# A change to a kernel

A Trainium2 kernel in raw Bass. Each change is traced through the code before it is run; then its result is given, and at the end why.

## The inputs

From the reference program:

~~~python
kernel_name = 'mk_vit_tower_cls_d2_tok_img1024_r4_776dd8'
~~~

The reference program's inputs, by name, type and shape:

~~~text
x: float32 [16, 3, 256, 256]
cls_tok: float32 [1, 1, 256]
L0_tok_learnable_weights: float32 [3]
L0_attn_Wq: float32 [256, 256]
L0_attn_Wk: float32 [256, 64]
L0_attn_Wv: float32 [256, 64]
L0_attn_Wo: float32 [256, 256]
L0_ffn_router_w: float32 [256, 4]
L0_ffn_router_b: float32 [4]
L0_ffn_w1: float32 [4, 256, 1024]
L0_ffn_w3: float32 [4, 256, 1024]
L0_ffn_w2: float32 [4, 1024, 256]
L1_attn_W_kqv: float32 [256, 768]
L1_attn_b_kqv: float32 [768]
L1_attn_W_proj: float32 [256, 256]
L1_attn_b_proj: float32 [256]
L1_attn_slopes: float32 [16]
L1_ffn_w_gate: float32 [1024, 256]
L1_ffn_w_up: float32 [1024, 256]
L1_ffn_w_down: float32 [256, 1024]
~~~

## The kernel

This version passes the check below. Parts that the changes do not touch are left out, as marked.

~~~python
import itertools
from contextlib import ExitStack
import numpy as np
import concourse.bass as bass
from concourse import mybir
ALU = mybir.AluOpType
ACT = mybir.ActivationFunctionType
AX = mybir.AxisListType
F32 = mybir.dt.float32
F16 = mybir.dt.float16
BF16 = mybir.dt.bfloat16
P = 128
B, CH, HW = 16, 3, 256
D = HW
NT = 2 * B + 1
CLS = 2 * B
NTOK = NT * P
PAD = 4
WP = HW + 2 * PAD
# ... lines 20 to 25 stand in the diff
        step(it * 2, 0, False)
        step(it * 2 + 1, 1, False)
    for n in range(2 * pairs, count):
        step(n, n % 2, n == count - 1)
class Scope:
    def __init__(self, nc, ctx, stage):
        self.nc, self.ctx, self.stage, self.sems = nc, ctx, stage, []
    def sb(self, name, shape, dt):
        return self.ctx.enter_context(self.nc.sbuf_tensor(f"{self.stage}_{name}", shape, dt))
    def ps(self, name, shape, dt=F32):
        return self.ctx.enter_context(self.nc.psum_tensor(f"{self.stage}_{name}", shape, dt))
    def sem(self, name):
        sem = self.ctx.enter_context(self.nc.semaphore(f"{self.stage}_{name}"))
        self.sems.append(sem)
        return sem
    def block(self):
        self.ctx.callback(self.clear)
        return self.ctx.enter_context(self.nc.Block())
    def clear(self):
        with self.nc.Block() as block:
            @block.sync
# ... lines 47 to 85 stand in the diff
        pads = s.sem("pads_zeroed")
        rows_zero = s.sem("expert_rows_zeroed")
# ... lines 88 to 350 stand in the diff
        self.MEAN = s.sb("MEAN", [P, NT], F32)
        self.DIFF = s.sb("DIFF", [P, NT], F32)
        self.VAR = s.sb("VAR", [P, NT], F32)
        self.STD = s.sb("STD", [P, NT], F32)
        self.RSTD = s.sb("RSTD", [P, NT], F32)
        self.stat = s.sem("stat_step")
        self.std = s.sem("std_ready")
    def vector(self, nc, dve):
        ST, MEAN, DIFF, VAR, stat = self.ST, self.MEAN, self.DIFF, self.VAR, self.stat
        nc.vector.tensor_tensor(MEAN[:], ST[:, :, 1], ST[:, :, 4], ALU.add)
        nc.vector.tensor_tensor(DIFF[:], ST[:, :, 1], ST[:, :, 4], ALU.subtract)
        nc.vector.tensor_tensor(VAR[:], ST[:, :, 2], ST[:, :, 5], ALU.add).then_inc(stat, 1)
# ... lines 363 to 369 left out
        nc.vector.reciprocal(self.RSTD[:], self.STD[:]).then_inc(stat, 1)
        dve.wait_ge(stat, 4)
    def scalar(self, nc, act):
        act.wait_ge(self.stat, 3)
        nc.scalar.activation(self.STD[:], self.VAR[:], ACT.Sqrt).then_inc(self.std, 1)
# ... lines 375 to 382 left out
KEY = HW
# ... lines 384 to 413 left out
        for bank in self.place[use]:
# ... lines 415 to 423 left out
def after(eng, sem, count):
    if not isinstance(count, int) or count > 0:
        eng.wait_ge(sem, count)
def image_steps(step, first=None):
# ... lines 428 to 433 left out
def attention(nc, stage, H, ST, w, wo, sel_q, sel_k, ident, blockdiag, stack_q, stack_k, rope=None, alibi=None):
# ... lines 435 to 449 left out
    with ExitStack() as ctx:
# ... lines 451 to 459 left out
        RAWO = s.sb("RAWO", [P, 2, D], F32)
        WH, WL = s.sb("WH", [P, 2, NCOL], F16), s.sb("WL", [P, 2, NCOL], F16)
        WOH, WOL = s.sb("WOH", [P, 2, D], F16), s.sb("WOL", [P, 2, D], F16)
        SELK = s.sb("SELK", [KR, 2, 4, P], F16)
# ... lines 464 to 467 left out
        MBD = s.sb("MBD", [P, NH, VW], F32)
# ... lines 469 to 511 left out
        consts = [(SELK[:], sel_k), (MBD[:], blockdiag), (RAWO[:], wo.rearrange("(k p) f -> p k f", p=P))]
# ... lines 513 to 540 left out
        c_in = s.sem("const_in")
# ... lines 542 to 623 left out
        def _(sp):
            for dst, src in firsts_:
                sp.dma_start(dst, src).then_inc(f_in, 16)
            for dst, src in consts:
                sp.dma_start(dst, src).then_inc(c_in, 16)
            if causal:
                sp.wait_ge(k_zero, 1)
                sp.wait_ge(bias_step, 6)
                for par in range(2):
                    for row, part in enumerate((AH, AL)):
                        a = 64 * par + 48 + row
                        sp.dma_start(AUG[a:a + 1, :, :], part[:, par, :]).then_inc(aug_in, 16)
# ... lines 636 to 639 left out
            def cls_values(m, par):
                after(sp, vbd, m - 1)
                sp.dma_start(VCB[:, par], VCD[m:m + 1, :].broadcast_to([P, NV])).then_inc(vcb[par], 16)
# ... lines 643 to 646 left out
            def query_stack(m, buf):
# ... lines 648 to 650 left out
                for src, blocks, ready in ((RH, (0, 1), rh), (RL, (2,), rl)):
                    sp.wait_ge(ready, m + 1)
                    for u in range(2):
                        rows = slice(64 * u, 64 * u + 64)
                        for b in blocks:
                            a = 64 * u + b * HD
                            if causal:
                                sp.dma_start(QS[a:a + HD, buf], src[rows]).then_inc(qs, 16)
# ... lines 659 to 672 left out
            def step(n):
                if alive(n):
                    max_rows(n, n % 3)
                if n == -2:
                    cls_values_out()
                if alive(n + 1):
                    cls_values(n + 1, (n + 1) % 2)
                if alive(n + 2):
                    query_stack(n + 2, (n + 2) % 3)
                    key_stack(n + 2, (n + 2) % 3)
            image_steps(step)
        @block.gpsimd
        def _(pool):
# ... lines 686 to 722 left out
            def add_bias(m):
# ... lines 724 to 726 left out
                two = slice(m * 2, m * 2 + 2)
# ... lines 728 to 758 left out
            def first(n):
# ... lines 760 to 786 left out
        def _(act):
# ... lines 788 to 858 left out
            def first(n):
# ... lines 860 to 920 left out
        def _(pe):
# ... lines 922 to 929 left out
            def weights(c, width):
# ... lines 931 to 1020 left out
            def half(h, rows):
# ... lines 1022 to 1243 left out
            def first(n):
# ... lines 1245 to 1254 left out
        def _(dve):
# ... lines 1256 to 1358 left out
            def score_max(m, u):
# ... lines 1360 to 1365 left out
                if causal and c == 0:
                    first, src = 4 * g, slot[:].rearrange("p a (h t) -> p a h t", t=P)
                else:
                    first, src = 2 * g, slot[:].rearrange("p a (h t) -> p a h t", t=KEY)
                out = MX[:, c].rearrange("p (u q) -> p u q", u=2)[:, :, first:first + (4 if causal and c == 0 else 2)]
                nc.vector.tensor_reduce(out, src, AX.X, ALU.max).then_inc(mx, 1)
            def part(a):
# ... lines 1373 to 1421 left out
            def add_out(m):
# ... lines 1423 to 1427 left out
                two = slice(m * 2, m * 2 + 2)
# ... lines 1429 to 1432 left out
            def first(n):
# ... lines 1434 to 1530 left out
def experts(nc, H, ST, XS, ident, router_w, router_b, w1, w3, w2, moe_sq, moe_rows):
    with ExitStack() as ctx:
# ... lines 1533 to 1560 left out
        M = s.sb("M", [P, NT, E4], F32)
        SUMS = s.sb("SUMS", [P, 2, 32 + NT, E4], F32)
# ... lines 1563 to 1578 left out
        c_in = s.sem("const_in")
# ... lines 1580 to 1616 left out
        def halves(m):
            e, kind = m // 3, m % 3
            return [a[:, e * 2048:(e + 1) * 2048] for a in ((W1H, W1L), (W3H, W3L), (W2H, W2L))[kind]]
# ... lines 1620 to 1640 left out
            def step(j, par):
                if not isinstance(j, int) or j + 2 < NBLK:
                    sp.wait_ge(xt, j + 1)
                    load(j + 2, par)
                if not isinstance(j, int) or j >= 1:
                    store(j - 1, 1 - par)
# ... lines 1647 to 1668 left out
        def _(act):
# ... lines 1670 to 1688 left out
            def high(j, par, fp):
                act.wait_ge(prod, j * 4 + fp + 1)
                if fp == 0 and (not isinstance(j, int) or j >= 2):
                    act.wait_ge(yf, j - 1)
                nc.scalar.activation(GH[:, par, 2 * fp:2 * fp + 2], GF[:, fp % 2].rearrange("p (f t) -> p f t", f=2), ACT.Copy).then_inc(gh, 1)
# ... lines 1694 to 1699 left out
            def step(j, par):
                silu(j, 0)
                if not isinstance(j, int) or j + 1 < NBLK:
                    x_high(j + 1, 1 - par)
                silu(j, 1)
                high(j, par, 0)
                silu(j, 2)
                high(j, par, 1)
                silu(j, 3)
                high(j, par, 2)
                if not isinstance(j, int) or j >= 1:
                    y_copy(j - 1, 1 - par)
                high(j, par, 3)
# ... lines 1713 to 1778 left out
            def step(j, par):
                e = expert(j)
                before = not isinstance(j, int) or j >= 1
                if before:
                    e1 = expert(j - 1)
                pe.wait_ge(xl, j + 1)
                up(j, par, 0, e)
                if not isinstance(j, int) or j + 1 < NBLK:
                    turn(j + 1, 1 - par)
                up(j, par, 1, e)
                if before:
                    down(j - 1, 1 - par, 0, e1)
                up(j, par, 2, e)
                if before:
                    down(j - 1, 1 - par, 1, e1)
                up(j, par, 3, e)
# ... lines 1795 to 1799 left out
        def _(dve):
# ... lines 1801 to 1867 left out
            dve.sem_inc(slots, 1)
# ... lines 1869 to 1872 left out
            dve.sem_inc(table, 1)
            for m in range(NM):
                hi, lo = halves(m)
                dve.wait_ge(wh, m + 1)
                nc.vector.scalar_tensor_tensor(out=lo, in0=RAW[:, m % 2], scalar=WS, in1=hi, op0=ALU.mult, op1=ALU.subtract).then_inc(wl, 1)
            def x_low(j, par):
                dve.wait_ge(xh, j + 1)
                nc.vector.tensor_tensor(XTL[:, par], PT[:], XTH[:, par], ALU.subtract).then_inc(xl, 1)
# ... lines 1881 to 1886 left out
            def low(j, par, fp):
                dve.wait_ge(gh, j * 4 + fp + 1)
                nc.vector.tensor_tensor(GL[:, par, 2 * fp:2 * fp + 2], GF[:, fp % 2].rearrange("p (f t) -> p f t", f=2), GH[:, par, 2 * fp:2 * fp + 2], ALU.subtract).then_inc(gl, 1)
            x_low(0, 0)
            def step(j, par):
                product(j, 0)
                if not isinstance(j, int) or j + 1 < NBLK:
                    x_low(j + 1, 1 - par)
                product(j, 1)
                low(j, par, 0)
                product(j, 2)
                low(j, par, 1)
                product(j, 3)
                low(j, par, 2)
                low(j, par, 3)
# ... lines 1902 to 1911 left out
def bit_ffn(nc, H, ST, wg, wu, wd, ident):
    with ExitStack() as ctx:
# ... lines 1914 to 1917 left out
        ONES = s.sb("ONES", [P, P], F32)
# ... lines 1919 to 1925 left out
        XS = s.sb("XS", [P, NT], F32)
# ... lines 1927 to 1949 left out
        wq = s.sem("weight_step")
# ... lines 1951 to 1982 left out
        def after(eng, sem, count):
            if not isinstance(count, int) or count > 0:
                eng.wait_ge(sem, count)
# ... lines 1986 to 1991 left out
        def _(pool):
            pool.memset(ONES[:], 1.0).then_inc(ones, 1)
# ... lines 1994 to 1997 left out
            def x_integers(t, par):
                pool.wait_ge(xr, t + 1)
                after(pool, xp, t - 1)
                pool.tensor_tensor(XI[:, par], XR[:, par], MAG[:].broadcast_to([P, D]), ALU.subtract).then_inc(xi, 1)
            def u_integers(t, par):
                pool.wait_ge(ur, t + 1)
                after(pool, up_, t - 1)
                pool.tensor_tensor(UI[:, par], UR[:, par], MAG[:].broadcast_to([P, F]), ALU.subtract).then_inc(ui, 1)
            def step(k, odd):
                if live(k - 1):
                    u_integers(k - 1, (odd + 1) % 2)
                if live(k + 2):
                    x_integers(k + 2, odd % 2)
# ... lines 2011 to 2014 left out
        def _(act):
            st.scalar(nc, act)
            for m in range(3):
# ... lines 2018 to 2020 left out
                nc.scalar.activation(UR[:].rearrange("p a f -> p (a f)"), RAW[:, m], ACT.Abs, accum_out=WSUM[:, m:m + 1]).then_inc(ws, 1)
            act.wait_ge(ws, 3)
            act.wait_ge(wq, 2)
            for m in range(3):
                nc.scalar.activation(RAW[:, m], RAW[:, m], ACT.Copy, scale=WINV[:, m:m + 1], bias=MAGIC).then_inc(wr, 1)
            def x_round(t, par):
                after(act, xi, t - 1)
                nc.scalar.activation(XR[:, par], XA[:, t], ACT.Copy, scale=XS[:, bass.ds(t, 1)], bias=MAGIC).then_inc(xr, 1)
            def turn_x(t, par):
                act.wait_ge(xp, t + 1)
                after(act, up, t - 1)
                nc.scalar.activation(XT[:, par], PX[:], ACT.Copy).then_inc(xt, 1)
            def step(k, odd):
                par, other = odd % 2, (odd + 1) % 2
                if live(k):
                    act.wait_ge(gate, k + 1)
                    after(act, u, k)
                    nc.scalar.activation(SG[:], PG[:].rearrange("p a f -> p (a f)"), ACT.Silu, scale=XG[:, 0, bass.ds(k, 1)]).then_inc(sg, 1)
                if live(k - 1):
                    act.wait_ge(q2, 5 * (k - 1) + 4)
                    after(act, ui, k - 2)
                    nc.scalar.activation(UR[:, other], U[:, other], ACT.Copy, scale=Q2[:, other, 3:4], bias=MAGIC).then_inc(ur, 1)
                if live(k - 2):
                    act.wait_ge(up_, k - 1)
                    after(act, yf, k - 3)
                    nc.scalar.activation(UT[:, par], PT[:], ACT.Copy).then_inc(ut, 1)
                if live(k + 1):
                    turn_x(k + 1, other)
                if live(k + 2):
                    x_round(k + 2, par)
# ... lines 2051 to 2056 left out
        def _(pe):
            pe.wait_ge(ones, 1)
            pe.wait_ge(ws, 3)
            nc.tensor.matmul(PM[:, 0:3], ONES[:], WSUM[:, 0:3], start=True, stop=True).then_inc(wtot, 1)
# ... lines 2061 to 2087 left out
            def step(k, odd):
                par, other = odd % 2, (odd + 1) % 2
                if live(k):
                    gate_up(k, par)
                if live(k - 3):
                    down(k - 3, other)
                if live(k - 2):
                    turn_u(k - 2, par)
                if live(k + 1):
                    turn_x(k + 1, other)
# ... lines 2098 to 2101 left out
        def _(dve):
# ... lines 2103 to 2118 left out
            nc.vector.tensor_reduce(XM[:], XA[:], AX.X, ALU.max, apply_absolute_value=True).then_inc(q1, 1)
# ... lines 2120 to 2122 left out
            nc.vector.reciprocal(XS[:], XM[:]).then_inc(q1, 1)
# ... lines 2124 to 2127 left out
            nc.vector.tensor_scalar(XS[:], XS[:], 127.0, None, ALU.mult).then_inc(q1, 1)
# ... lines 2129 to 2132 left out
            def product(t, par):
# ... lines 2134 to 2136 left out
                nc.vector.scalar_tensor_tensor(out=U[:, par], in0=PU[:].rearrange("p a f -> p (a f)"), scalar=XG[:, 1, bass.ds(t, 1)], in1=SG[:],
                                               op0=ALU.mult, op1=ALU.mult).then_inc(u, 1)
                dve.wait_ge(u, t + 1)
                nc.vector.tensor_reduce(Q2[:, par, 0:1], U[:, par], AX.X, ALU.max, apply_absolute_value=True).then_inc(q2, 1)
# ... lines 2141 to 2143 left out
                nc.vector.reciprocal(Q2[:, par, 2:3], Q2[:, par, 1:2]).then_inc(q2, 1)
                dve.wait_ge(q2, 5 * t + 3)
                nc.vector.tensor_scalar(Q2[:, par, 3:4], Q2[:, par, 2:3], 127.0, None, ALU.mult).then_inc(q2, 1)
                nc.vector.tensor_scalar(WORTH[:, bass.ds(t, 1)], Q2[:, par, 1:2], WMEAN[:, 2:3], None, ALU.mult).then_inc(q2, 1)
            def step(k, odd):
                if live(k):
                    product(k, odd % 2)
                if live(k - 3):
                    t = k - 3
                    dve.wait_ge(q2, 5 * t + 5)
# ... lines 2154 to 2166 stand in the diff
                  alibi=(slopes, positions, b_at1, b_cols, bo_at1, masks))
        bit_ffn(nc, H, ST, wg, wu, wd, ident)
        store(nc, H, out)
def store(nc, H, out):
    with ExitStack() as ctx:
        s = Scope(nc, ctx, "out")
        out_done = s.sem("out_done")
        block = s.block()
        @block.sync
        def _(sp):
            sp.dma_start(out[:, 0, :], H[0:B, CLS, :]).then_inc(out_done, 16)
# ... lines 2178 to 2190 stand in the diff
def rope_order():
    c, par, d, p = np.meshgrid(np.arange(2), np.arange(2), np.arange(HD // 2), np.arange(NPAIR), indexing="ij")
    return ((2 * p + par) * HD + 2 * d + c).reshape(-1)
def pair_rows():
# ... lines 2195 to 2203 stand in the diff
    def select(rows_in, high, low):
        m = np.zeros((rows_in, 2, 4, P), np.float16)
        for i in range(4):
            for par in range(2):
                for d in range(HD):
                    src = d * 4 + i if rows_in < P else par * 64 + d * 4 + i
                    for blk in high:
                        m[src, 0, i, 64 * par + blk * HD + d] = 1
                    for blk in low:
                        m[src, 1, i, 64 * par + blk * HD + d] = 1
        return m
    c["sel_q"] = np.zeros((P, 2, 2, NPAIR, P), np.float16)
    for half, par, d, p in itertools.product(range(2), range(2), range(HD // 2), range(NPAIR)):
        for a, blocks in enumerate(((0, 1), (2,))):
            for blk in blocks:
                c["sel_q"][par * 64 + d * 8 + p, a, half, p, 64 * par + blk * HD + 8 * half + d] = 1
    c["sel_k0"] = select(4 * HD, (0, 2), (1,))
    c["sel_k1"] = select(P, (0, 2), (1,))
# ... lines 2222 to 2235 left out
    for par in range(2):
# ... lines 2237 to 2267 left out
    vit_tower(nc, out=out, **aps)
    r = run_bass_kernel_spmd(nc, [arrays], core_ids=[0])
    return r.results[0]["out"]
~~~

## The check

Each version is built for the chip and then run in the instruction-level simulator with its race detector on. The run must end, and the outputs must be finite and agree with the reference within bounds. A version can fail by a data race, a semaphore race, a deadlock, NaN or inf, wrong values, a read of memory that it has not written, or a refusal by the build. The simulator fills memory that was never written with NaN and refuses most reads of bytes that still belong to an earlier tile. The race detector takes semaphore waits and drains, with what follows from them, as order. Queue order serves between TensorE's matmuls and transposes, except in the row-tile case below; on another engine it does not order a compute instruction's write after an earlier compute instruction's read, whatever the distance. It also counts as data races, when nothing orders them, two engines on one PSUM bank and 32-partition quadrant, reads included; two matmuls from different row tiles of one tiling mode into one bank and quadrant; and two Pool instructions in which different Q7 cores both read or both write the same 16 partitions, the cores being counted from each operand's start partition. A wait on an engine's compute instruction covers its earlier compute instructions. Most reads of SBUF or PSUM bytes last written under another tensor's name are refused, padding included.

## Change 1, to the kernel above

~~~diff
--- before.py
+++ after.py
@@ -20,6 +20,9 @@
 EPS = 1e-5
 STEPS = B
 CR = 16
+F_LAP, F_SEVEN, F_LEFT, F_RIGHT, F_DIFF2, F_ONE = 0, 1, 2, 4, 6, 7
+_DIFF, _SMOOTH = (1, 0, -1), (1, 2, 1)
+FILTERS = ((1, -4, 1), (1,) * 7, _SMOOTH, _DIFF, tuple(-t for t in _SMOOTH), _DIFF, tuple(2 * t for t in _DIFF), (1,))
 def run_steps(eng, step, count=STEPS):
     pairs = (count - 1) // 2
     with eng.Fori(0, pairs) as it:
@@ -47,39 +50,36 @@
             def _(sp):
                 for sem in self.sems:
                     sp.sem_clear(sem)
-def tokenizer(nc, H, ST, XS, x, cls_tok, learn, c16, cd, cw):
+def tokenizer(nc, H, ST, XS, x, cls_tok, learn, bands, less, cw):
     with ExitStack() as ctx:
         s = Scope(nc, ctx, "tok")
         X = s.sb("X", [P, B, CH, 2, HW], F32)
-        C16 = s.sb("C16", [P, 10, P], F16)
-        CD = s.sb("CD", [P, 6, P], F16)
+        BAND = s.sb("BAND", [P, 2, len(FILTERS), HW], F16)
+        LESS = s.sb("LESS", [P, P], F16)
         CW = s.sb("CW", [P, 2, HW], F32)
-        M = s.sb("M", [P, 6, 2, WP], F32)
+        M = s.sb("M", [P, 6, 2, HW], F32)
         MH = s.sb("MH", [P, 6, 2, WP], F16)
         ML = s.sb("ML", [P, 6, 2, WP], F16)
-        S1 = s.sb("S1", [P, 2, WP], F32)
-        U4 = s.sb("U4", [P, 2, WP], F32)
-        T3 = H[:, 24:28, :].rearrange("p (j c) w -> p j c w", c=2)
-        U7 = H[:, 28:32, :].rearrange("p (j c) w -> p j c w", c=2)
-        T3H, T3L, U7H, U7L = (H[:, 6 * i:6 * i + 6, :].bitcast(F16).rearrange("p j (c w) -> p j c w", c=2) for i in range(4))
-        GX2 = s.sb("GX2", [P, 2, 512], F32)
-        GY2 = s.sb("GY2", [P, 2, 512], F32)
-        DV = s.sb("DV", [P, 2, 2, HW], F32)
-        DW = s.sb("DW", [P, 2, 2, HW], F32)
+        VH = s.sb("VH", [P, 2, 2, HW], F16)
+        VL = s.sb("VL", [P, 2, 2, HW], F16)
+        G2 = s.sb("G2", [P, 2, 2, 2, HW], F32)
+        DW = s.sb("DW", [P, 512], F32)
         SUMS = s.sb("SUMS", [P, 3, 6], F32)
         SC1 = s.sb("SC1", [P, 4], F32)
         SC2 = s.sb("SC2", [P, 4], F32)
-        SCORE = s.sb("SCORE", [P, B * CH], F32)
+        SCORE = s.sb("SCORE", [P, 2, CH], F32)
         WT = s.sb("WT", [P, B, CH], F32)
-        TOT = s.sb("TOT", [P, B], F32)
-        RT = s.sb("RT", [P, B], F32)
+        TOT = s.sb("TOT", [P, 2], F32)
         LW = s.sb("LW", [P, CH], F32)
         LS = s.sb("LS", [P, 4], F32)
         LE = s.sb("LE", [P, CH], F32)
         ONES = s.sb("ONES", [P, P], F32)
         ZERO = s.sb("ZERO", [P, 2, D], F32)
         CLSROW = s.sb("CLSROW", [B, D], F32)
-        G = [[s.ps(f"{n}{k}", [P, 512]) for k in range(2)] for n in ("gx", "gy", "lp", "box")]
+        PB = s.ps("pb", [P, 2, 512])
+        PA = [s.ps(f"pa{q}", [P, 2, 512]) for q in range(2)]
+        PE_ = s.ps("pe", [P, 512])
+        PSC = s.ps("psc", [P, 512])
         x_in = [s.sem("x_in0"), s.sem("x_in1")]
         const_in = s.sem("const_in")
         small_in = s.sem("small_in")
@@ -88,263 +88,297 @@
         prob = s.sem("prob_ready")
         prob16 = s.sem("prob_rounded")
         split = s.sem("prob_split")
-        row2 = s.sem("row_pair_sum")
-        row3 = s.sem("row_121_sum")
-        row4 = s.sem("row_four_sum")
-        row6 = s.sem("row_six_sum")
-        row7 = s.sem("row_seven_sum")
-        t3h, t3l = s.sem("row_121_high"), s.sem("row_121_low")
-        u7h, u7l = s.sem("row_seven_high"), s.sem("row_seven_low")
-        full = [s.sem(f"{n}_full") for n in ("gx", "gy", "lp", "box")]
+        b_full = s.sem("laplace_and_rows_full")
+        a_full = s.sem("gradients_full")
+        e_full = s.sem("deviation_full")
+        v_hi, v_lo = s.sem("seven_high"), s.sem("seven_low")
+        lp_sum = s.sem("laplace_summed")
         sq = s.sem("squares_ready")
-        lp_sum = s.sem("laplace_summed")
         e2 = s.sem("edge_squared")
         edge = s.sem("edge_summed")
-        dev = s.sem("deviation_ready")
         devw = s.sem("deviation_weighted")
         var = s.sem("variance_summed")
-        comb = s.sem("score_step")
+        part = s.sem("score_part")
+        comb = s.sem("score_ready")
+        tot = s.sem("score_totals")
+        wstep = s.sem("weight_step")
+        weights = s.sem("weights_ready")
+        first_in = s.sem("first_channel_in")
+        mixed = s.sem("second_channel_in")
+        token = s.sem("tokens_ready")
+        learn_step = s.sem("learn_step")
         exps = s.sem("learn_exp")
-        wsm = s.sem("weight_step")
-        tot = s.sem("totals_ready")
-        fused = s.sem("fuse_step")
-        score_part = s.sem("score_part")
+        cls_zero = s.sem("cls_zeroed")
+        cls_row = s.sem("cls_row_in")
         block = s.block()
         x_v = x.rearrange("b s (c p) w -> b p s c w", p=P)
+        def image_loop(eng, step):
+            step(0, 0, True, False)
+            with eng.Fori(0, B // 2 - 1) as it:
+                step(it * 2 + 1, 1, False, False)
+                step(it * 2 + 2, 0, False, False)
+            step(B - 1, 1, False, True)
         @block.sync
         def _(sp):
-            sp.dma_start(C16[:], c16).then_inc(const_in, 16)
-            sp.dma_start(CD[:], cd).then_inc(const_in, 16)
-            sp.dma_start(CW[:], cw).then_inc(const_in, 16)
-            sp.dma_start(CLSROW[:], cls_tok[0].broadcast_to([B, D])).then_inc(small_in, 16)
-            sp.dma_start(LW[:], learn.rearrange("(a c) -> a c", a=1).broadcast_to([P, CH])).then_inc(small_in, 16)
             def load(n, par):
                 for c in range(CH):
                     sp.dma_start(X[:, n, c], x_v[n, :, c]).then_inc(x_in[par], 16)
             load(0, 0)
+            sp.dma_start(BAND[:], bands).then_inc(const_in, 16)
+            sp.dma_start(LESS[:], less).then_inc(const_in, 16)
+            sp.dma_start(CW[:], cw).then_inc(const_in, 16)
             load(1, 1)
+            sp.dma_start(CLSROW[:], cls_tok[0].broadcast_to([B, D])).then_inc(small_in, 16)
+            sp.dma_start(LW[:], learn.rearrange("(a c) -> a c", a=1).broadcast_to([P, CH])).then_inc(small_in, 16)
             with sp.Fori(1, B // 2) as it:
                 for par in range(2):
                     sp.wait_ge(x_in[par], it * 16 * CH)
                     load(it * 2 + par, par)
-            sp.wait_ge(pads, 4)
+            sp.wait_ge(pads, 6)
             with sp.Fori(0, NBLK) as j:
                 sp.dma_start(XS[bass.ds(j * BS, BS), :].rearrange("(c p) d -> p c d", p=P), ZERO[:]).then_inc(rows_zero, 16)
             sp.wait_ge(rows_zero, 16 * NBLK)
         @block.gpsimd
         def _(pool):
-            pool.memset(M[:, :, :, 0:PAD], 0.0).then_inc(pads, 1)
-            pool.memset(M[:, :, :, PAD + HW:WP], 0.0).then_inc(pads, 1)
+            pool.sem_inc(split, CR)
+            for half in (MH, ML):
+                pool.memset(half[:, :, :, 0:PAD], 0.0).then_inc(pads, 1)
+                pool.memset(half[:, :, :, PAD + HW:WP], 0.0).then_inc(pads, 1)
             pool.memset(ONES[:], 1.0).then_inc(pads, 1)
             pool.memset(ZERO[:], 0.0).then_inc(pads, 1)
-            pool.wait_ge(pads, 4)
-            def front(k, j):
-                pool.wait_ge(prob, k + 1)
-                pool.wait_ge(row6, CR + k)
-                pool.tensor_tensor(S1[:, :, 0:WP - 1], M[:, j, :, 0:WP - 1], M[:, j, :, 1:WP], ALU.add).then_inc(row2, 1)
-                pool.wait_ge(row2, k + 1)
-                pool.tensor_tensor(U4[:, :, 0:WP - 3], S1[:, :, 0:WP - 3], S1[:, :, 2:WP - 1], ALU.add).then_inc(row4, 1)
-                pool.tensor_tensor(T3[:, j % 2], S1[:, :, PAD - 1:PAD + HW - 1], S1[:, :, PAD:PAD + HW], ALU.add).then_inc(row3, 1)
-            def low(k, j):
-                pool.wait_ge(t3h, k + 1)
-                pool.tensor_tensor(T3L[:, j], T3[:, j % 2], T3H[:, j], ALU.subtract).then_inc(t3l, 1)
-            def back(k, q):
-                pool.wait_ge(dev, CR + k + 1)
-                pool.wait_ge(var, CR + k - 1)
-                pool.tensor_tensor(DW[:, q], DV[:, q], CW[:], ALU.mult).then_inc(devw, 1)
-            pool.wait_ge(const_in, 48)
-            for c in range(CH):
-                front(c, c)
-                low(c, c)
-            def step(n, par, last):
+            def halves(n, par, first):
                 for c in range(CH):
-                    if not last:
-                        front(n * 3 + 3 + c, 3 * (1 - par) + c)
-                    back(n * 3 + c, (3 * par + c) % 2)
-                    if not last:
-                        low(n * 3 + 3 + c, 3 * (1 - par) + c)
-            run_steps(pool, step)
+                    k, j = n * 3 + c, 3 * par + c
+                    pool.wait_ge(prob, k + 1)
+                    if not first:
+                        pool.wait_ge(e_full, CR + k - 5)
+                    pool.tensor_copy(MH[:, j, :, PAD:PAD + HW], M[:, j]).then_inc(prob16, 1)
+                    pool.wait_ge(prob16, k + 1)
+                    pool.tensor_tensor(ML[:, j, :, PAD:PAD + HW], M[:, j], MH[:, j, :, PAD:PAD + HW], ALU.subtract).then_inc(split, 1)
+            halves(0, 0, True)
+            def step(n, par, first, last):
+                if not last:
+                    halves(n + 1, 1 - par, first)
+            image_loop(pool, step)
         @block.scalar
         def _(act):
-            act.wait_ge(pads, 3)
-            def front(n, par):
+            act.sem_inc(edge, CR)
+            act.sem_inc(sq, CR)
+            act.sem_inc(v_hi, CR)
+            def sigmoids(n, par):
                 act.wait_ge(x_in[par], (n - par) * (8 * CH) + 16 * CH)
                 for c in range(CH):
                     k, j = n * 3 + c, 3 * par + c
-                    act.wait_ge(dev, CR + k - 5)
-                    nc.scalar.activation(M[:, j, :, PAD:PAD + HW], X[:, n, c], ACT.Sigmoid).then_inc(prob, 1)
+                    act.wait_ge(split, CR + k - 5)
+                    nc.scalar.activation(M[:, j], X[:, n, c], ACT.Sigmoid).then_inc(prob, 1)
             def high(k, j):
-                act.wait_ge(full[3], CR + k - 5)
-                act.wait_ge(row3, k + 1)
-                nc.scalar.activation(T3H[:, j], T3[:, j % 2], ACT.Copy).then_inc(t3h, 1)
-                act.wait_ge(row7, k + 1)
-                nc.scalar.activation(U7H[:, j], U7[:, j % 2], ACT.Copy).then_inc(u7h, 1)
-            def squares(k, q):
-                act.wait_ge(full[0], k + 1)
+                q = j % 2
+                act.wait_ge(b_full, k + 1)
+                act.wait_ge(e_full, CR + k - 1)
+                nc.scalar.activation(VH[:, q], PB[:, :, HW:512], ACT.Copy).then_inc(v_hi, 1)
+            def squares(k, j):
+                q = j % 2
+                act.wait_ge(a_full, k + 1)
                 act.wait_ge(edge, CR + k - 1)
-                nc.scalar.activation(GX2[:, q], G[0][q][:], ACT.Square)
-                act.wait_ge(full[1], k + 1)
-                nc.scalar.activation(GY2[:, q], G[1][q][:], ACT.Square).then_inc(sq, 1)
-            def root(k, q, jj):
+                nc.scalar.activation(G2[:, q], PA[q][:].rearrange("p w (f h) -> p w f h", f=2), ACT.Square).then_inc(sq, 1)
+            def root(k, j):
+                q = j % 2
                 act.wait_ge(e2, k + 1)
-                nc.scalar.activation(GY2[:, q], GX2[:, q], ACT.Sqrt, accum_out=SUMS[:, 0, jj:jj + 1]).then_inc(edge, 1)
-            act.sem_inc(edge, CR)
-            act.sem_inc(sq, CR)
-            front(0, 0)
-            for c in range(CH):
-                high(c, c)
-            def step(n, par, last):
-                if not last:
-                    front(n + 1, 1 - par)
+                nc.scalar.activation(G2[:, q, :, 1], G2[:, q, :, 0], ACT.Sqrt, accum_out=SUMS[:, 0, j:j + 1]).then_inc(edge, 1)
+            sigmoids(0, 0)
+            high(0, 0)
+            def scale_first(n):
+                act.wait_ge(weights, n + 1)
+                nc.scalar.activation(H[:, bass.ds(n * 2, 2), :], X[:, n, 0], ACT.Copy, scale=WT[:, n, 0:1]).then_inc(first_in, 1)
+            def step(n, par, first, last):
                 for c in range(CH):
                     k, j = n * 3 + c, 3 * par + c
+                    squares(k, j)
+                    if not (last and c == 2):
+                        high(k + 1, (j + 1) % 6)
                     if c == 0:
                         act.wait_ge(comb, CR + n - 1)
-                    squares(k, j % 2)
-                    if not last:
-                        high(k + 3, (j + 3) % 6)
-                    if c:
-                        root(k - 1, (j - 1) % 2, j - 1)
-                root(n * 3 + 2, (3 * par + 2) % 2, 3 * par + 2)
-            run_steps(act, step)
-            act.wait_ge(wsm, 1)
-            nc.scalar.activation(LE[:], LW[:], ACT.Exp, bias=LS[:, 0:1], accum_out=LS[:, 1:2]).then_inc(exps, 1)
-            act.wait_ge(fused, 3)
-            with act.Fori(0, B) as n:
-                nc.scalar.activation(H[:, bass.ds(n * 2, 2), :], X[:, n, 0], ACT.Copy, scale=WT[:, n, 0:1]).then_inc(fused, 1)
+                    root(k, j)
+                    if c == 0 and not last:
+                        sigmoids(n + 1, 1 - par)
+                    if c == 2 and not first:
+                        scale_first(n - 1)
+                if first:
+                    act.wait_ge(learn_step, 1)
+                    nc.scalar.activation(LE[:], LW[:], ACT.Exp, bias=LS[:, 0:1], accum_out=LS[:, 1:2]).then_inc(exps, 1)
+            image_loop(act, step)
+            scale_first(B - 1)
         @block.tensor
         def _(pe):
-            pe.sem_inc(full[3], CR)
+            pe.sem_inc(e_full, CR)
             pe.wait_ge(const_in, 48)
-            def band(out, q, k0, src, first, last, consts):
-                same, to0, to1 = k0, k0 + 1, k0 + 2
-                nc.tensor.matmul(out[q][:], consts[:, same], src(slice(0, 2)), start=first, stop=False, skip_group_check=True)
-                nc.tensor.matmul(out[q][:, 0:HW], consts[:, to0], src(1), start=False, stop=False, skip_group_check=True)
-                return nc.tensor.matmul(out[q][:, HW:512], consts[:, to1], src(0), start=False, stop=last, skip_group_check=True)
-            def step(n, par, last):
+            pe.wait_ge(pads, 6)
+            chunks = [(half, kc) for half in (MH, ML) for kc in range(2)]
+            window = (slice(0, P + 3), slice(P - 3, HW))
+            def laplace_rows(k, j):
+                pe.wait_ge(split, CR + k + 1)
+                pe.wait_ge(v_lo, CR + k)
+                pe.wait_ge(lp_sum, CR + k)
+                for w in range(2):
+                    out = PB[:, w].rearrange("p (f h) -> p f h", f=2)
+                    for i, (half, kc) in enumerate(chunks):
+                        a = PAD + w * P
+                        cols = slice(0, HW) if i == 0 else window[kc]
+                        nc.tensor.matmul(out[:, :, cols], half[:, j, kc, a:a + P], BAND[:, kc, F_LAP:F_LAP + 2, cols],
+                                         start=i == 0, stop=False, skip_group_check=True)
+                    for shift in (-1, 1):
+                        for half, kc in chunks:
+                            a = PAD + w * P + shift
+                            own = slice(kc * P, kc * P + P)
+                            mm = nc.tensor.matmul(out[:, 0, own], half[:, j, kc, a:a + P], BAND[:, kc, F_ONE, own],
+                                                  start=False, stop=shift == 1 and half is ML and kc == 1, skip_group_check=True)
+                mm.then_inc(b_full, 1)
+            def gradients(k, j):
+                q = j % 2
+                pe.wait_ge(sq, CR + k - 1)
+                for w in range(2):
+                    out = PA[q][:, w].rearrange("p (f h) -> p f h", f=2)
+                    for shift, f in ((-1, F_LEFT), (1, F_RIGHT)):
+                        for i, (half, kc) in enumerate(chunks):
+                            a = PAD + w * P + shift
+                            opens = shift == -1 and i == 0
+                            cols = slice(0, HW) if opens else window[kc]
+                            nc.tensor.matmul(out[:, :, cols], half[:, j, kc, a:a + P], BAND[:, kc, f:f + 2, cols],
+                                             start=opens, stop=False, skip_group_check=True)
+                    for i, (half, kc) in enumerate(chunks):
+                        a = PAD + w * P
+                        mm = nc.tensor.matmul(out[:, 1, window[kc]], half[:, j, kc, a:a + P], BAND[:, kc, F_DIFF2, window[kc]],
+                                              start=False, stop=i == 3, skip_group_check=True)
+                mm.then_inc(a_full, 1)
+            def deviation(k, j):
+                q = j % 2
+                pe.wait_ge(v_lo, CR + k + 1)
+                pe.wait_ge(var, CR + k)
+                for i, half in enumerate((MH, ML)):
+                    nc.tensor.matmul(PE_[:], LESS[:], half[:, j, :, PAD:PAD + HW], start=i == 0, stop=False, skip_group_check=True)
+                for hc in range(2):
+                    for half in (VH, VL):
+                        for wc in range(2):
+                            cols = window[wc]
+                            mm = nc.tensor.matmul(PE_[:, hc * HW + cols.start:hc * HW + cols.stop], half[:, q, wc, hc * P:hc * P + P],
+                                                  BAND[:, wc, F_SEVEN, cols], start=False, stop=half is VL and wc == 1, skip_group_check=True)
+                mm.then_inc(e_full, 1)
+            def total(n, par):
+                pe.wait_ge(comb, CR + n + 1)
+                pe.wait_ge(weights, n)
+                nc.tensor.matmul(PSC[:, 0:CH], ONES[:], SCORE[:, par], start=True, stop=True).then_inc(tot, 1)
+            laplace_rows(0, 0)
+            gradients(0, 0)
+            def step(n, par, first, last):
                 for c in range(CH):
                     k, j = n * 3 + c, 3 * par + c
-                    q = j % 2
-                    pe.wait_ge(split, k + 1)
-                    pe.wait_ge(sq, CR + k - 1)
-                    for i, (half, k0, sh) in enumerate(((MH, 0, 1), (ML, 0, 1), (MH, 3, -1), (ML, 3, -1))):
-                        a = PAD + sh
-                        mm = band(G[0], q, k0, lambda r: half[:, j, r, a:a + HW], i == 0, i == 3, C16)
-                    mm.then_inc(full[0], 1)
-                    pe.wait_ge(lp_sum, CR + k - 1)
-                    for i, half in enumerate((MH, ML)):
-                        band(G[2], q, 6, lambda r: half[:, j, r, PAD:PAD + HW], i == 0, False, C16)
-                        for a in (PAD - 1, PAD + 1):
-                            mm = nc.tensor.matmul(G[2][q][:], C16[:, 9], half[:, j, :, a:a + HW], start=False,
-                                                  stop=(i == 1 and a > PAD), skip_group_check=True)
-                    mm.then_inc(full[2], 1)
-                    pe.wait_ge(t3l, k + 1)
-                    for i, half in enumerate((T3H, T3L)):
-                        mm = band(G[1], q, 0, lambda r: half[:, j, r, :], i == 0, i == 1, CD)
-                    mm.then_inc(full[1], 1)
-                    pe.wait_ge(u7l, k + 1)
-                    pe.wait_ge(dev, CR + k - 1)
-                    for i, half in enumerate((U7H, U7L)):
-                        mm = band(G[3], q, 3, lambda r: half[:, j, r, :], i == 0, i == 1, CD)
-                    mm.then_inc(full[3], 1)
-            run_steps(pe, step)
-            pe.wait_ge(comb, CR + STEPS)
-            nc.tensor.matmul(G[0][0][:, 0:B * CH], ONES[:], SCORE[:], start=True, stop=True).then_inc(tot, 1)
+                    more = not (last and c == 2)
+                    if more:
+                        laplace_rows(k + 1, (j + 1) % 6)
+                    deviation(k, j)
+                    if c == 1 and not first:
+                        total(n - 1, 1 - par)
+                    if more:
+                        gradients(k + 1, (j + 1) % 6)
+            image_loop(pe, step)
+            total(B - 1, 1)
         @block.vector
         def _(dve):
-            for ahead in (row6, dev, var, lp_sum, comb):
+            for ahead in (v_lo, lp_sum, var, comb):
                 dve.sem_inc(ahead, CR)
-            dve.wait_ge(pads, 3)
-            def front(k, j):
-                dve.wait_ge(prob, k + 1)
-                dve.wait_ge(full[3], CR + k - 5)
-                nc.vector.tensor_copy(MH[:, j], M[:, j]).then_inc(prob16, 1)
-                dve.wait_ge(prob16, k + 1)
-                nc.vector.tensor_tensor(ML[:, j], M[:, j], MH[:, j], ALU.subtract).then_inc(split, 1)
-            def seven(k, j):
-                dve.wait_ge(row3, k + 1)
-                dve.wait_ge(row4, k + 1)
-                nc.vector.tensor_tensor(U7[:, j % 2], U4[:, :, PAD - 3:PAD - 3 + HW], S1[:, :, PAD + 1:PAD + 1 + HW], ALU.add).then_inc(row6, 1)
-                dve.wait_ge(row6, CR + k + 1)
-                nc.vector.tensor_tensor(U7[:, j % 2], U7[:, j % 2], M[:, j, :, PAD + 3:PAD + 3 + HW], ALU.add).then_inc(row7, 1)
+            dve.wait_ge(const_in, 48)
+            nc.vector.memset(H[:, CLS, :], 0.0).then_inc(cls_zero, 1)
+            dve.wait_ge(small_in, 32)
+            dve.wait_ge(cls_zero, 1)
+            nc.vector.tensor_copy(H[0:B, CLS, :], CLSROW[:]).then_inc(cls_row, 1)
+            nc.vector.tensor_reduce(LS[:, 0:1], LW[:], AX.X, ALU.max, negate=True).then_inc(learn_step, 1)
+            dve.wait_ge(cls_row, 1)
+            nc.vector.bn_stats(ST[:, CLS, :], H[:, CLS, :])
+            def laplace(k, j):
+                dve.wait_ge(b_full, k + 1)
+                nc.vector.tensor_reduce(SUMS[:, 1, j:j + 1], PB[:, :, 0:HW], AX.XY, ALU.add, apply_absolute_value=True).then_inc(lp_sum, 1)
             def low(k, j):
-                dve.wait_ge(u7h, k + 1)
-                nc.vector.tensor_tensor(U7L[:, j], U7[:, j % 2], U7H[:, j], ALU.subtract).then_inc(u7l, 1)
-            def back(k, j):
+                q = j % 2
+                dve.wait_ge(v_hi, CR + k + 1)
+                nc.vector.tensor_tensor(VL[:, q], PB[:, :, HW:512], VH[:, q], ALU.subtract).then_inc(v_lo, 1)
+            def edge_square(k, j):
                 q = j % 2
                 dve.wait_ge(sq, CR + k + 1)
-                nc.vector.tensor_tensor(GX2[:, q], GX2[:, q], GY2[:, q], ALU.add).then_inc(e2, 1)
-                dve.wait_ge(full[2], k + 1)
-                nc.vector.tensor_reduce(SUMS[:, 1, j:j + 1], G[2][q][:], AX.X, ALU.add, apply_absolute_value=True).then_inc(lp_sum, 1)
-                dve.wait_ge(full[3], CR + k + 1)
-                dve.wait_ge(var, CR + k - 1)
-                nc.vector.scalar_tensor_tensor(out=DV[:, q], in0=G[3][q][:].rearrange("p (c w) -> p c w", c=2), scalar=-1.0 / 49.0,
-                                               in1=M[:, j, :, PAD:PAD + HW], op0=ALU.mult, op1=ALU.add).then_inc(dev, 1)
-            def finish(k, j):
-                q = j % 2
+                nc.vector.tensor_tensor(G2[:, q, :, 0], G2[:, q, :, 0], G2[:, q, :, 1], ALU.add).then_inc(e2, 1)
+            def variance(k, j):
+                dve.wait_ge(e_full, CR + k + 1)
+                dve.wait_ge(var, CR + k)
+                nc.vector.scalar_tensor_tensor(out=DW[:], in0=PE_[:], scalar=1.0 / 2401.0, in1=CW[:].rearrange("p c w -> p (c w)"),
+                                               op0=ALU.mult, op1=ALU.mult).then_inc(devw, 1)
                 dve.wait_ge(devw, k + 1)
-                nc.vector.tensor_tensor_reduce(out=DW[:, q], in0=DW[:, q], in1=DV[:, q], scale=1.0, scalar=0.0,
+                nc.vector.tensor_tensor_reduce(out=DW[:], in0=DW[:], in1=PE_[:], scale=1.0, scalar=0.0,
                                                op0=ALU.mult, op1=ALU.add, accum_out=SUMS[:, 2, j:j + 1]).then_inc(var, 1)
-            for c in range(CH):
-                front(c, c)
-                seven(c, c)
-                low(c, c)
-            def step(n, par, last):
+            def combine(n, par):
+                dve.wait_ge(edge, CR + n * 3 + 3)
+                dve.wait_ge(var, CR + n * 3 + 3)
+                dve.wait_ge(lp_sum, CR + n * 3 + 3)
+                a = slice(3 * par, 3 * par + 3)
+                nc.vector.tensor_scalar(SC1[:, 0:3], SUMS[:, 2, a], 0.58, None, ALU.mult).then_inc(part, 1)
+                dve.wait_ge(part, n * 2 + 1)
+                nc.vector.scalar_tensor_tensor(out=SC2[:, 0:3], in0=SUMS[:, 1, a], scalar=0.21, in1=SC1[:, 0:3],
+                                               op0=ALU.mult, op1=ALU.add).then_inc(part, 1)
+                dve.wait_ge(part, n * 2 + 2)
+                nc.vector.scalar_tensor_tensor(out=SCORE[:, par], in0=SUMS[:, 0, a], scalar=0.42, in1=SC2[:, 0:3],
+                                               op0=ALU.mult, op1=ALU.add).then_inc(comb, 1)
+            def weigh(n):
+                dve.wait_ge(tot, n + 1)
+                nc.vector.tensor_reduce(TOT[:, 0:1], PSC[:, 0:CH], AX.X, ALU.add).then_inc(wstep, 1)
+                dve.wait_ge(wstep, n * 3 + 1)
+                nc.vector.tensor_scalar(TOT[:, 0:1], TOT[:, 0:1], 2.0, 2e-6, ALU.mult, ALU.add).then_inc(wstep, 1)
+                dve.wait_ge(wstep, n * 3 + 2)
+                nc.vector.reciprocal(TOT[:, 1:2], TOT[:, 0:1]).then_inc(wstep, 1)
+                dve.wait_ge(wstep, n * 3 + 3)
+                nc.vector.scalar_tensor_tensor(out=WT[:, n], in0=PSC[:, 0:CH], scalar=TOT[:, 1:2], in1=LE[:],
+                                               op0=ALU.mult, op1=ALU.add).then_inc(weights, 1)
+            def mix(n, c):
+                two = bass.ds(n * 2, 2)
+                if c == 1:
+                    dve.wait_ge(first_in, n + 1)
+                else:
+                    dve.wait_ge(mixed, n + 1)
+                nc.vector.scalar_tensor_tensor(out=H[:, two, :], in0=X[:, n, c], scalar=WT[:, n, c:c + 1],
+                                               in1=H[:, two, :], op0=ALU.mult, op1=ALU.add).then_inc(mixed if c == 1 else token, 1)
+            def stats(n):
+                dve.wait_ge(token, n + 1)
+                for c in range(2):
+                    nc.vector.bn_stats(ST[:, n * 2 + c, :], H[:, n * 2 + c, :])
+            laplace(0, 0)
+            low(0, 0)
+            def step(n, par, first, last):
                 for c in range(CH):
                     k, j = n * 3 + c, 3 * par + c
-                    if not last:
-                        front(k + 3, 3 * (1 - par) + c)
-                    back(k, j)
-                    if not last:
-                        seven(k + 3, 3 * (1 - par) + c)
-                    finish(k, j)
-                    if not last:
-                        low(k + 3, 3 * (1 - par) + c)
-                dve.wait_ge(edge, CR + n * 3 + 3)
-                dve.wait_ge(var, CR + n * 3 + 3)
-                a = slice(3 * par, 3 * par + 3)
-                nc.vector.tensor_scalar(SC1[:, 0:3], SUMS[:, 2, a], 0.58, None, ALU.mult).then_inc(score_part, 1)
-                dve.wait_ge(score_part, n * 2 + 1)
-                nc.vector.scalar_tensor_tensor(out=SC2[:, 0:3], in0=SUMS[:, 1, a], scalar=0.21, in1=SC1[:, 0:3],
-                                               op0=ALU.mult, op1=ALU.add).then_inc(score_part, 1)
-                dve.wait_ge(score_part, n * 2 + 2)
-                nc.vector.scalar_tensor_tensor(out=SCORE[:, bass.ds(n * 3, 3)], in0=SUMS[:, 0, a], scalar=0.42, in1=SC2[:, 0:3],
-                                               op0=ALU.mult, op1=ALU.add).then_inc(comb, 1)
-            run_steps(dve, step)
-            dve.wait_ge(small_in, 32)
-            nc.vector.tensor_reduce(LS[:, 0:1], LW[:], AX.X, ALU.max, negate=True).then_inc(wsm, 1)
-            dve.wait_ge(exps, 1)
-            nc.vector.reciprocal(LS[:, 2:3], LS[:, 1:2]).then_inc(wsm, 1)
-            dve.wait_ge(wsm, 2)
-            nc.vector.tensor_scalar(LE[:], LE[:], LS[:, 2:3], 0.5, ALU.mult, ALU.mult).then_inc(wsm, 1)
-            dve.wait_ge(tot, 1)
-            score = G[0][0][:, 0:B * CH].rearrange("p (b c) -> p b c", c=CH)
-            nc.vector.tensor_reduce(TOT[:], score, AX.X, ALU.add).then_inc(wsm, 1)
-            dve.wait_ge(wsm, 4)
-            nc.vector.tensor_scalar(TOT[:], TOT[:], 1e-6, None, ALU.add).then_inc(wsm, 1)
-            dve.wait_ge(wsm, 5)
-            nc.vector.reciprocal(RT[:], TOT[:]).then_inc(wsm, 1)
-            dve.wait_ge(wsm, 6)
-            nc.vector.scalar_tensor_tensor(out=WT[:], in0=score, scalar=0.5, in1=RT[:].rearrange("p (b a) -> p b a", a=1).broadcast_to([P, B, CH]),
-                                           op0=ALU.mult, op1=ALU.mult).then_inc(fused, 1)
-            dve.wait_ge(fused, 1)
-            nc.vector.tensor_tensor(WT[:], WT[:], LE[:].rearrange("p (a c) -> p a c", a=1).broadcast_to([P, B, CH]), ALU.add).then_inc(fused, 1)
-            nc.vector.memset(H[:, CLS, :], 0.0).then_inc(fused, 1)
-            dve.wait_ge(fused, 3)
-            nc.vector.tensor_copy(H[0:B, CLS, :], CLSROW[:])
-            with dve.Fori(0, B // 2) as it:
-                pair = [it * 2, it * 2 + 1]
-                for c in (1, 2):
-                    for u, n in enumerate(pair):
-                        dve.wait_ge(fused, n + 4) if c == 1 else dve.wait_ge(wsm, it * 4 + u + 7)
-                        two = bass.ds(n * 2, 2)
-                        nc.vector.scalar_tensor_tensor(out=H[:, two, :], in0=X[:, n, c], scalar=WT[:, n, c:c + 1],
-                                                       in1=H[:, two, :], op0=ALU.mult, op1=ALU.add).then_inc(wsm, 1)
-                for u, n in enumerate(pair):
-                    dve.wait_ge(wsm, it * 4 + u + 9)
-                    for c in range(2):
-                        nc.vector.bn_stats(ST[:, n * 2 + c, :], H[:, n * 2 + c, :])
-            nc.vector.bn_stats(ST[:, CLS, :], H[:, CLS, :])
+                    edge_square(k, j)
+                    if not (last and c == 2):
+                        laplace(k + 1, (j + 1) % 6)
+                        low(k + 1, (j + 1) % 6)
+                    variance(k, j)
+                    if first:
+                        continue
+                    if c == 0:
+                        combine(n - 1, 1 - par)
+                    if c == 1:
+                        weigh(n - 1)
+                    if c == 2:
+                        mix(n - 1, 1)
+                        mix(n - 1, 2)
+                        stats(n - 1)
+                if first:
+                    dve.wait_ge(exps, 1)
+                    nc.vector.reciprocal(LS[:, 2:3], LS[:, 1:2]).then_inc(learn_step, 1)
+                    dve.wait_ge(learn_step, 2)
+                    nc.vector.tensor_scalar(LE[:], LE[:], LS[:, 2:3], 0.5, ALU.mult, ALU.mult).then_inc(learn_step, 1)
+                    dve.wait_ge(learn_step, 3)
+            image_loop(dve, step)
+            combine(B - 1, 1)
+            weigh(B - 1)
+            mix(B - 1, 1)
+            mix(B - 1, 2)
+            stats(B - 1)
 class Stats:
     def __init__(self, s, ST):
         self.ST = ST
@@ -2154,13 +2188,13 @@
                     dve.wait_ge(yf, t + 1)
                     nc.vector.scalar_tensor_tensor(out=H[:, t, :], in0=PY[:, 0:D], scalar=WORTH[:, bass.ds(t, 1)], in1=H[:, t, :], op0=ALU.mult, op1=ALU.add).then_inc(yd, 1)
             slots(step)(dve)
-def vit_tower(nc, x, cls_tok, learn, c16, cd, cw, w_at0, wo_at0, sel_q, sel_k0, sel_k1, blockdiag, stack_q0, stack_q1, stack_k, trig_q, trig_k,
+def vit_tower(nc, x, cls_tok, learn, bands, less, cw, w_at0, wo_at0, sel_q, sel_k0, sel_k1, blockdiag, stack_q0, stack_q1, stack_k, trig_q, trig_k,
               w_at1, b_at1, b_cols, wo_at1, bo_at1, slopes, positions, masks, ident, router_w, router_b, w1, w3, w2, wg, wu, wd, moe_sq, moe_rows, out):
     with ExitStack() as ctx:
         H = ctx.enter_context(nc.sbuf_tensor("H", [P, NT, D], F32))
         ST = ctx.enter_context(nc.sbuf_tensor("ST", [P, NT, 6], F32))
         XS = nc.dram_tensor("moe_xs", (ROWS, D), F32).ap()
-        tokenizer(nc, H, ST, XS, x, cls_tok, learn, c16, cd, cw)
+        tokenizer(nc, H, ST, XS, x, cls_tok, learn, bands, less, cw)
         attention(nc, "at0", H, ST, w_at0, wo_at0, sel_q, sel_k0, ident, blockdiag, stack_q0, stack_k, rope=(trig_q, trig_k))
         experts(nc, H, ST, XS, ident, router_w, router_b, w1, w3, w2, moe_sq, moe_rows)
         attention(nc, "at1", H, ST, w_at1, wo_at1, sel_q, sel_k1, ident, blockdiag, stack_q1, stack_k,
@@ -2178,13 +2212,13 @@
             with sp.Fori(0, B) as b:
                 sp.dma_start(out[b, 1:HW + 1, :].rearrange("(c p) d -> p c d", p=P), H[:, bass.ds(b * 2, 2), :]).then_inc(out_done, 16)
             sp.wait_ge(out_done, 16 * (B + 1))
-def band(lo, hi, taps):
-    full = np.zeros((2 * P, 2 * P), np.float32)
-    for o in range(2 * P):
-        for i, t in zip(range(lo, hi + 1), taps):
-            if 0 <= o + i < 2 * P:
+def band(taps):
+    full, reach = np.zeros((HW, HW), np.float32), len(taps) // 2
+    for o in range(HW):
+        for i, t in zip(range(-reach, reach + 1), taps):
+            if 0 <= o + i < HW:
                 full[o + i, o] = t
-    return [full[:P, :P], full[P:, :P], full[:P, P:]]
+    return full
 def head_order():
     a, par, d, i = np.meshgrid(np.arange(2), np.arange(2), np.arange(HD), np.arange(4), indexing="ij")
     return ((2 * (2 * i + a) + par) * HD + d).reshape(-1)
@@ -2195,9 +2229,8 @@
     return np.concatenate([np.arange(0, HD, 2), np.arange(1, HD, 2)])
 def shape_constants():
     c = {}
-    smooth = band(-1, 1, (1, 2, 1))
-    c["c16"] = np.stack(smooth + [-m for m in smooth] + band(-1, 1, (1, -4, 1)) + [np.eye(P)], 1).astype(np.float16)
-    c["cd"] = np.stack(band(-1, 1, (1, 0, -1)) + band(-3, 3, (1,) * 7), 1).astype(np.float16)
+    c["bands"] = np.stack([band(taps) for taps in FILTERS], 1).reshape(2, P, len(FILTERS), HW).transpose(1, 0, 2, 3).astype(np.float16)
+    c["less"] = (-49 * np.eye(P)).astype(np.float16)
     n = np.array([min(i + 3, HW - 1) - max(i - 3, 0) + 1 for i in range(HW)], np.float32)
     c["cw"] = (n[:, None] * n[None, :] / 49.0).astype(np.float32).reshape(2, P, HW).transpose(1, 0, 2).copy()
     c["ident"] = np.eye(P, dtype=np.float32)
~~~

### Trace

1. Hunks in order.
- Constants: `F_*` indices and eight `FILTERS`.
- Tokenizer tiles: `BAND`, `LESS`, `VH/VL`, `G2`, `DW`, `SCORE` by parity. PSUM becomes `PB` (2 banks), `PA` (2×2), `PE_` (1), `PSC` (1).
- Semaphores: `b_full`, `a_full`, `e_full`, `v_hi`, `v_lo`, `tot`, `weights` and others replace the row sums.
- Engine programs: Pool splits M, ACT does sigmoid, `high`, squares, root and first channel, PE filters, DVE reduces and mixes.
- `vit_tower`, `band` and `shape_constants`: new signature and tables `bands`, `less`.

2. PSUM space. A [P, 2, 512] F32 tile takes 4 KiB per partition, two 2 KiB banks. 2 + 4 + 1 + 1 = 8 banks, exactly the eight there are. `PB[:, w]` is therefore one bank, holding the Laplacian in columns 0:256 and the seven-row sum in columns 256:512.

3. Is the filter arithmetic right? `half[:, j, kc, a:a+P]` is stationary with K = image rows and M = 128 image columns; the moving `BAND[:, kc, f:f+2, cols]` gives [w, f, h]. `window` is 0:131 and 125:256, covering the reach of 3 from either row chunk. The first matmul covers 0:256 with start, so both halves of the bank are written before accumulation. `F_LAP`=0 with 1 gives (1,-4,1) and seven ones; `F_ONE` adds the side columns. Left smooth/diff, right minus-smooth/diff and the doubled diff make both gradients, with signs lost in the square. `deviation` yields box − 49·M, and 1/2401 with `CW` restores the old weighted variance. The values agree.

4. Weights: `TOT*2 + 2e-6`, its reciprocal, times `PSC`, gives 0.5·score/(total + 1e-6), plus `LE`, as before. `LE` is complete at `learn_step` 3, before the first `weigh`.

5. Operands. `scalar_tensor_tensor` in `variance` has `PE_` as its only PSUM input, and `tensor_tensor_reduce` has `in1=PE_` only. In `low`, `PB` is the single PSUM input. `weigh` reads `PSC` and SBUF. Pool touches only SBUF. The one-PSUM-input limit holds.

6. Slot reuse of M, MH and ML. `sigmoids` waits `split` ≥ 16+k−5, so splits 0..k−6 are finished before slot j is rewritten. `halves` waits `e_full` ≥ 16+k−5, so deviation k−6 is finished; the laplace rows and gradients of k−6 precede it on PE. Pads are waited for with `pe.wait_ge(pads, 6)`.

7. PA and G2. `gradients(k)` waits `sq` ≥ 16+k−1, so squares of k−2 have read the same parity. `squares(k)` waits `edge` ≥ 16+k−1, so root k−2 is done. `root` waits `e2` k+1, after DVE has read both parts. Only ACT reads PA.

8. PB has three users. PE writes in `laplace_rows(k)` after `pe.wait_ge(v_lo, CR + k)` and `pe.wait_ge(lp_sum, CR + k)`, so the rewrite is held until DVE has finished with k−1; `low` itself followed `v_hi`, which covers ACT's read. Writes against reads are therefore ordered.

9. Are the readers of PB kept apart from each other? ACT: `act.wait_ge(b_full, k + 1)`, `act.wait_ge(e_full, CR + k - 1)`, then `nc.scalar.activation(VH[:, q], PB[:, :, HW:512], ACT.Copy)`. DVE: `dve.wait_ge(b_full, k + 1)`, then `nc.vector.tensor_reduce(SUMS[:, 1, j:j + 1], PB[:, :, 0:HW], ...)`. The columns are disjoint, but for each w both halves lie in the same 2 KiB bank and on all 128 partitions, so in all four quadrants. The Trainium skill's PSUM page says two engines on one bank and quadrant collide even when both read and even at disjoint columns.

10. First trip, k=0. `e_full` is raised to 16 by `pe.sem_inc(e_full, CR)` and ACT asks for 15, so only `b_full` ≥ 1 holds it. DVE asks for `b_full` ≥ 1 after its CLS work, which nothing on ACT awaits before `high(0, 0)`. DVE does not wait for `v_hi` until `low`, after the reduce was issued. ACT never waits on `lp_sum`. No path orders the reduce against the copy in either direction.

11. Could a later wait order them in the middle? For k=4, `high(4)` needs `b_full` 5 and `e_full` 19 (deviations 0..2). `laplace(4)` comes after `edge_square(3)` and needs `b_full` 5. `high(4)` is likewise issued after `squares(3)`, and `edge_square(3)` waits only for those squares, not for `high(4)`. `root(3)`, which follows `edge_square` through `e2`, comes after `high(4)`. So the pair is unordered there too, and likewise at k=47.

12. Other banks. `PE_`: PE writes after `var` ≥ 16+k, DVE reads after `e_full`. `PSC`: `total(n)` waits `weights` ≥ n, so the previous `weigh` has finished its reads. Both have one reader engine.

13. Deadlock? In step 0, PE's `laplace_rows(1)` needs `split` 18 and `low(0)`; DVE's prologue supplies the latter. ACT's `high(1)` needs `b_full` 2, then `root(0)` needs `e2` 1 from `edge_square(0)`, which needs only `squares(0)`. Image 1's sigmoids follow `root(0)`, ahead of PE's `laplace_rows(3)`. `combine(n-1)` at c=0, `total` and `weigh` at c=1 and `scale_first`/`mix` at c=2 run in dependency order. No cycle appears.

14. Weighing. Values, slots and progress close. The uncovered pair is ACT's copy and DVE's reduce on the PB banks, released by the same `b_full` increment at k=0 and at each later k. It is structural, so the race detector is expected to report it on the first channel, ahead of any output comparison.

Verdict before the run: it fails with a data race (chance of passing: 5 in 100).

### Result

The version failed with a data race.

~~~text
PsumBankConflict: PSUM bank conflict (core 0): Activation READ(tok_pb) and the earlier DVE READ(tok_pb) both use PSUM bank 0, partitions 0-31, and nothing orders them: the earlier instruction is DVE instruction #5 and engine Activation is only synchronized with DVE instructions through #0.
Prior Instruction I-1397 : DVE TensorReduce wait:S[tok_laplace_and_rows_full]>=1 out=[dt.float32@tok_SUMS_set+6:[[18, 128], [1, 1]]] in=[dt.float32@tok_pb_set:[[1024, 128], [512, 2], [1, 256]]] op=AluOpType.add axis=AxisListType.XY apply_absolute_value=True  update:S[tok_laplace_summed]++1
Current Instruction I-280 : ACT Activation wait:S[tok_deviation_full]>=15 out=[dt.float16@tok_VH_set:[[1024, 128], [1, 512]]] in=[dt.float32@tok_pb_set+256:[[1024, 128], [512, 2], [1, 256]], 0, 1, 0] func=ActivationFunctionType.Copy  update:S[tok_seven_high]++1
~~~

## Trying a fix

Steps 9 to 11 found this pair: Activation's copy I-280 and DVE's reduce I-1397, both reading bank 0 of `tok_pb`. The repair tried here is to order them. Waiting for `v_hi` in `laplace` puts the reduce after the copy at every k.

~~~diff
--- before.py
+++ after.py
@@ -297,4 +297,5 @@
             def laplace(k, j):
                 dve.wait_ge(b_full, k + 1)
+                dve.wait_ge(v_hi, CR + k + 1)
                 nc.vector.tensor_reduce(SUMS[:, 1, j:j + 1], PB[:, :, 0:HW], AX.XY, ALU.add, apply_absolute_value=True).then_inc(lp_sum, 1)
             def low(k, j):
~~~

The reduce now follows `high(k)`, and PE's rewrite of `PB` still waits for `lp_sum` and `v_lo`. The new risk is a deadlock, but `high(k)` follows `squares(k - 1)` and needs only `b_full` k + 1 and deviations through k - 2, none of which needs `laplace(k)`. The preload of 16 matches the added count. The other banks and slot reuses trace as ordered, though a fault hidden behind this early stop remains possible. Chance of passing: 88 in 100.

The patched version passed the check.

The pass confirms that the added `v_hi` wait removes the reported conflict and that progress and values hold in the simulator; the patched version was not run on a chip. The patch cures the fault. It gives up only the unordered overlap of copy and reduce, and DVE's freedom to reduce first; the kept `b_full` wait is now redundant. A wait in `high` for `lp_sum` ≥ `CR + k + 1` would order the pair the other way.

## Why change 1 failed

The deciding rule, from the Trainium skill's PSUM page, is that two engines may not touch one bank and quadrant unordered, reads and disjoint columns included. A chip would be harmed where the reads overlap in time: that page measured ScalarE-read against VectorE-read raising `PSUM_COLLISION` with mostly wrong data. Before the change, each `lp` and `box` tile had its own bank and DVE alone read it.

The trace in hindsight. The forecast of a failure was right, and by the real cause. Steps 9 and 10 decided it and hold: one bank despite disjoint columns, and no wait between the two readers. The failing run confirms the k=0 pair; the claims of step 11 for k=4 and k=47 follow from the code but were not reached by that run. The pass of the patched version fits steps 3, 4 and 13 on values and progress in the simulator.

To carry over. When a change packs two results into one PSUM bank, list every engine that reads or writes either half, and look for a wait that orders each pair of accesses by two different engines in a common 32-partition quadrant, reads against reads included. Disjoint columns and a shared "full" semaphore do not separate them.
